# A change to a kernel

A Trainium2 kernel in raw Bass. Each change is traced through the code before it is run; then its result is given, and at the end why.

## The kernel

This version passes the check below. Parts that the changes do not touch are left out, as marked.

~~~python
from contextlib import ExitStack
import numpy as np
import concourse.bass as bass
from concourse import mybir
F32 = mybir.dt.float32
I32 = mybir.dt.int32
I16 = mybir.dt.int16
BF16 = mybir.dt.bfloat16
ALU = mybir.AluOpType
ACT = mybir.ActivationFunctionType
AX_X = mybir.AxisListType.X
P = 128
# ... lines 13 to 15 left out
TILES = -(-N // P)
# ... lines 17 to 77 left out
    def __init__(self, eng, sem, base=0, took=None):
        self.eng, self.sem, self.base, self.n, self.took = eng, sem, base, 0, took
# ... lines 80 to 90 left out
def build(nc, a, out):
# ... lines 92 to 94 left out
    with ctx:
        def sb(name, shape, dt=F32, where=ctx):
            return where.enter_context(nc.sbuf_tensor(name, shape, dt))
        t = {
            "rc": dram("rc_tab", (NP,)),
# ... lines 100 to 109 left out
        s = {
# ... lines 111 to 122 left out
            "ident": sb("ident", [P, P]),
# ... lines 124 to 159 left out
def broadcast(ap, shape, axis):
    return ap.unsqueeze(axis).broadcast_to(shape)
# ... lines 162 to 191 left out
def setup(nc, a, t, s):
    B = BODIES
    with ExitStack() as ctx:
        def sb(name, shape, dt=F32):
            return ctx.enter_context(nc.sbuf_tensor(name, shape, dt))
        sem = Semaphores(nc, ctx, "su_")
# ... lines 198 to 201 left out
        more_i, more, upto, before = sb("more_i", [P, B], I32), sb("more", [P, B]), sb("upto", [P, B]), sb("before", [P, B])
# ... lines 203 to 209 left out
        whole, through, late = sb("whole", [1, GROUPS - 1]), sb("through", [1, GROUPS - 1]), sb("late", [1, 2])
        spread = sb("spread", [P, 4, P])
        at_i = sb("at_i", [P, 1], I32)
        ps = ctx.enter_context(nc.psum_tensor("su_ps", [P, 512], F32))
# ... lines 214 to 233 left out
        def _(dve):
# ... lines 235 to 246 left out
            do.put(dve.tensor_scalar(s["ident"][:], s["iota"][:], part_f[:], None, ALU.is_equal))
# ... lines 248 to 277 left out
            for n in range(4):
                do.put(dve.tensor_scalar(spread[:, n], s["ident"][:], col[:, n:n + 1], None, ALU.mult))
# ... lines 280 to 309 left out
        sb = lambda n, shape: ctx.enter_context(nc.sbuf_tensor(f"{name}_ln_{n}", shape, F32))
        sem = lambda n: new_sem(f"ln_{n}")
# ... lines 312 to 328 left out
        for u in range(G):
            do.put(dve.bn_stats(self.stats[:, u], rows[u]))
        do.sync()
        dve.sem_inc(self.took, 1)
        for u in range(G):
            do.put(dve.bn_aggr(self.mv[:, u], self.stats[:, u]))
        do.sync()
        dve.tensor_scalar(self.var[:], self.mv[:, :, 1], 1e-5, None, ALU.add).then_inc(self.var_ready, 1)
        dve.wait_ge(self.std_ready, g + 1)
        do(dve.reciprocal(self.var[:], self.std[:]))
        dve.wait_ge(self.free, g + 1)
        for u in range(G):
            do.put(dve.tensor_scalar(out(g, u)[:, 0:D], rows[u], self.mv[:, u, 0:1], self.var[:, u:u + 1],
                                     ALU.subtract, ALU.mult))
        do.sync()
        if sumsq:
            for u in range(G):
                do(dve.tensor_tensor_reduce(out=self.junk[:], in0=out(g, u)[:, 0:D], in1=out(g, u)[:, 0:D],
                                            scale=1.0, scalar=0.0, op0=ALU.mult, op1=ALU.add,
                                            accum_out=out(g, u)[:, D:D + 1]))
        dve.sem_inc(self.ready, 1)
        assert do.n == per_group
def sage(nc, a, t, s):
    sage_first(nc, a, t, s)
    sage_second(nc, a, t, s)
def side_weights(sp, a, w1d, w2d, w_in):
    for h in range(2):
        half = slice(64 * h, 64 * h + 64)
        sp.dma_start(w1d[half, half], a["L2_gnn_W_fc1"]).then_inc(w_in, 16)
        for n, column in enumerate((2, 0, 1, 3)):
            sp.dma_start(w2d[half, P * h + 32 * n:P * h + 32 * n + 32],
                         a["L2_gnn_W_fc2"][:, 32 * column:32 * column + 32]).then_inc(w_in, 16)
def sage_first(nc, a, t, s):
    PRE = 4
    with ExitStack() as ctx:
        def sb(name, shape, dt=F32):
            return ctx.enter_context(nc.sbuf_tensor(f"s0_{name}", shape, dt))
        sem = Semaphores(nc, ctx, "s0_")
        ps = ctx.enter_context(nc.psum_tensor("s0_ps", [P, 8, 512], F32))
        agg, degs = sb("agg", [P, NT, P]), sb("degs", [P, NT])
        parted = sb("parted", [P, 2, P])
        rows = sb("rows", [P, SLOTS, D])
        onehot = sb("onehot", [P, U, P])
        halves = [onehot[:, u].bitcast(BF16).rearrange("p (n two) -> p n two", two=2)[:, :, 1] for u in range(U)]
        es = sb("es", [P, BUFS, SIDE])
        w1d = sb("w1d", [P, P])
        w2d = sb("w2d", [P, 2 * P])
        hT = sb("hT", [P, 2 * P])
        wrow = sb("wrow", [P, BUFS, WB, WW])
        wl, wr, bl = sb("wl", [P, HID]), sb("wr", [P, HID]), sb("bl", [1, HID])
        xT = sb("xT", [P, NP])
        h0 = sb("h0", [P, TILES, HID])
        rc, some = sb("rc", [P, TILES]), sb("some", [P, TILES])
        ea = sb("ea", [P, BUFS, SIDE16])
        eh = sb("eh", [P, P])
        erow = sb("erow", [P, BUFS, EB // P, EF])
        src8 = sb("src8", [P, BODIES, EB // P], I32)
        wep1 = sb("wep1", [P, 16])
        wep = sb("wep", [P, 8, 16])
        bep = sb("bep", [P, 1])
        wedge = sb("wedge", [P, D])
        atte = sb("atte", [P, D])
        wa1 = sb("wa1", [P, 4])
        wa = sb("wa", [P, 8, 4])
        hsum = sb("hsum", [P, G, HID])
        last_agg = sb("last_agg", [P, G, P])
        ystage = sb("ystage", [P, G, 3, HID], BF16)
        yrest = sb("yrest", [P, 3, HID])
        setup_in, w_in, edge_w_in = sem("setup_in"), sem("w_in"), sem("edge_w_in")
        w1d_zero, agg_zero, wa_own, wa_ready = sem("w1d_zero"), sem("agg_zero"), sem("wa_own"), sem("wa_ready")
        gathered = [sem(f"gathered{u}_") for u in range(SLOTS)]
        onehot_ready, step_done, added = sem("onehot_ready"), sem("step_done"), sem("added")
        x_src, x_own, x_free, took = sem("x_src"), sem("x_own"), sem("x_free"), sem("took")
        es_in = [sem(f"es_in{b}_") for b in range(BUFS)]
        ea_in = [sem(f"ea_in{b}_") for b in range(BUFS)]
        w_out = [sem(f"w_out{b}_") for b in range(BUFS)]
        erow_out = [sem(f"erow_out{b}_") for b in range(BUFS)]
        e4_ready = sem("e4_ready")
        h_psum, h_ready, w_psum, w_ready = sem("h_psum"), sem("h_ready"), sem("w_psum"), sem("w_ready")
        eh_psum, eh_ready, ae_psum, erow_ready = sem("eh_psum"), sem("eh_ready"), sem("ae_psum"), sem("erow_ready")
# ... lines 409 to 414 stand in the diff
        late_stored = [sem(f"late_stored{h}_") for h in range(2)]
        h0_out, lifted = sem("h0_out"), sem("lifted")
        numbers, numbered = ps[:, 6, 0:P], sem("numbered")
        block = ctx.enter_context(nc.Block(no_gpsimd_drain=True))
        N_SETUP = 16 * 4
        STATIC = GROUPS - 1
        part_of = lambda k: next(((g, k - READY[g]) for g in range(STATIC) if READY[g] <= k < READY[g] + G + 2), None)
        @block.sync
        def _(sp):
            for x in late_stored:
                sp.sem_inc(x, 16)
            for b in range(AHEAD):
                sp.dma_start(es[:, b], a["side64"][:, b * SIDE:(b + 1) * SIDE]).then_inc(es_in[b], 16)
            for tile, name in ((wep1, "W_ep"), (bep, "b_ep"), (wedge, "W_edge")):
                sp.dma_start(tile[:], a["eight_" + name]).then_inc(edge_w_in, 16)
            sp.dma_start(atte[:], a["L3_gnn_att_edge"].rearrange("h c -> (h c)").partition_broadcast(P)).then_inc(edge_w_in, 16)
            sp.dma_start(src8[:], a["src"][0:EBP].rearrange("(b p g) -> p b g", p=P, g=EB // P)).then_inc(edge_w_in, 16)
            for b in range(AHEAD):
                sp.dma_start(ea[:, b], a["side16"][:, b * SIDE16:(b + 1) * SIDE16]).then_inc(ea_in[b], 16)
            sp.wait_ge(w1d_zero, 2)
            side_weights(sp, a, w1d, w2d, w_in)
            sp.dma_start(wl[:], a["L0_gnn_Wl0"]).then_inc(setup_in, 16)
            sp.dma_start(wr[:], a["L0_gnn_Wr0"]).then_inc(setup_in, 16)
            sp.dma_start(bl[:], a["L0_gnn_bl0"].rearrange("(o n) -> o n", o=1)).then_inc(setup_in, 16)
            sp.dma_start(xT[:], a["xT"]).then_inc(setup_in, 16)
            h_rows = t["h0"].rearrange("(g u p) f -> g p u f", p=P, u=G)
            y_rows = t["ys"].rearrange("(g u p) f -> g p u f", p=P, u=G)
            for g in range(STATIC):
                for u in range(G):
# ... lines 444 to 452 stand in the diff
                    sp.wait_ge(staged, e * G + (STATIC * G + hi))
                    sp.sem_inc(took, 1)
                    sp.dma_start(y_rows[bass.ds(g, 1)].rearrange("o p u f -> (o p) u f")[:, lo:hi],
                                 ystage[:, lo:hi].rearrange("p u s d -> p u (s d)")).then_inc(late_stored[h], 16)
                    if h == 0:
                        sp.wait_ge(summed, e * G + (STATIC * G + G))
                        sp.sem_inc(took, 1)
                        sp.dma_start(h_rows[bass.ds(g, 1)].rearrange("o p u f -> (o p) u f"), hsum[:]).then_inc(h0_out, 16)
            for x in stored:
                sp.wait_ge(x, 16 * STATIC)
            for x in late_stored:
                sp.wait_ge(x, late_trips(sp, s) * 16 + 16)
                sp.sem_inc(took, 1)
            sp.wait_ge(h0_out, late_trips(sp, s) * 16 + 16 * STATIC)
            sp.sem_inc(took, 1)
            sp.wait_ge(rc_out, 16)
            for b in range(BUFS):
                sp.wait_ge(erow_out[b], 16 * len(range(b, BODIES, BUFS)))
                sp.wait_ge(ea_in[b], 16 * len(range(b, BODIES + AHEAD, BUFS)))
                sp.wait_ge(es_in[b], 16 * len(range(b, BODIES + AHEAD, BUFS)))
                sp.wait_ge(w_out[b], 16 * len(range(b, BODIES, BUFS)))
        @block.gpsimd
        def _(pool):
            for n in range(U * LAST):
                if n % 4 == 0 and n >= SLOTS:
                    pool.wait_ge(step_done, n + 4 - SLOTS)
                pool.indirect_dma_start(rows[:, n % SLOTS, :], None, a["x"],
                                        bass.IndirectOffsetOnAxis(ap=s["srcS"][:, n:n + 1], axis=0)).then_inc(gathered[n % SLOTS], 16)
            with pool.Fori(0, window_trips(pool, s)) as e:
                pool.wait_ge(x_src, e + 1)
                pool.sem_inc(took, 1)
                pool.wait_ge(x_free, e + 1)
                pool.sem_inc(took, 1)
                for u in range(U):
                    pool.indirect_dma_start(rows[:, U + u, :], None, a["x"],
                                            bass.IndirectOffsetOnAxis(ap=s["src8"][:, u:u + 1], axis=0)).then_inc(gathered[U + u], 16)
        @block.scalar
        def _(act):
            act.activation(agg[:].rearrange("p t n -> p (t n)"), s["ones"][:, 0:1].broadcast_to([P, NT * P]), ACT.Copy,
                           scale=0.0).then_inc(agg_zero, 1)
            act.activation(degs[:], s["ones"][:, 0:1].broadcast_to([P, NT]), ACT.Copy, scale=0.0).then_inc(agg_zero, 1)
            edge_blocks = t["edge"].rearrange("(b p k) -> b p k", p=P, k=EB // P * EF)
            def store_edges(k):
                h = k % BUFS
                act.wait_ge(src_ready, k + 1)
                act.wait_ge(erow_ready, k + 2)
                act.dma_start(edge_blocks[k], erow[:, h].rearrange("p g f -> p (g f)")).then_inc(erow_out[h], 16)
            def high(q, u):
                act.wait_ge(summed, G * q + (u + 1))
                if isinstance(q, int):
                    if q:
                        act.wait_ge(stored[u], 16 * q)
                elif u in (0, 4):
                    act.wait_ge(late_stored[u // 4], (q - STATIC) * 16 + 16)
                act.activation(ystage[:, u, 0], hsum[:, u], ACT.Relu).then_inc(hi_ready, 1)
            def middle(q, u):
                act.wait_ge(rest_ready, G * q + (u + 1))
                act.copy(ystage[:, u, 1], yrest[:, u % 3]).then_inc(mid_ready, 1)
            for k in range(BODIES):
                h, nxt = k % BUFS, (k + AHEAD) % BUFS
                act.wait_ge(h_psum, k + 1)
                act.activation(hT[:], ps[:, 5, 0:2 * P], ACT.Silu, scale=1.0 / 8).then_inc(h_ready, 1)
                act.wait_ge(w_psum, k + 1)
                if k >= BUFS:
                    act.wait_ge(w_out[h], 16 * (k // BUFS))
                act.activation(wrow[:, h, :, 0:D], ps[:, 7, :].rearrange("p (n d) -> p n d", n=WB), ACT.Copy,
                               scale=SILU_NORM / 8).then_inc(w_ready, 1)
                if PRE <= k < PRE + TILES:
                    act.wait_ge(pre_psum, k - PRE + 1)
                    act.copy(h0[:, k - PRE], ps[:, 5, HID:2 * HID]).then_inc(pre_ready, 1)
                act.wait_ge(w_ready, k + 2)
                act.wait_ge(e4_ready, k + 1)
                act.dma_start(t["w"][:, k * (WB * WW):(k + 1) * (WB * WW)],
                              wrow[:, h].rearrange("p n f -> p (n f)")).then_inc(w_out[h], 16)
                if k:
                    store_edges(k - 1)
                act.dma_start(ea[:, nxt], a["side16"][:, (k + AHEAD) * SIDE16:(k + AHEAD + 1) * SIDE16]).then_inc(ea_in[nxt], 16)
                act.dma_start(es[:, nxt], a["side64"][:, (k + AHEAD) * SIDE:(k + AHEAD + 1) * SIDE]).then_inc(es_in[nxt], 16)
                if part_of(k):
                    g, u = part_of(k)
                    if u < G:
                        high(g, u)
# ... lines 535 to 540 stand in the diff
                        high(e + STATIC, u)
                    if u:
                        middle(e + STATIC, u - 1)
        @block.tensor
        def _(pe):
            pe.wait_ge(wa_ready, 1)
            pe.wait_ge(w_in, 160)
            def step(bank, slot, u):
                pe.matmul(ps[:, bank, 0:P], rows[:, slot], onehot[:, u], start=(u == 0), stop=(u == U - 1))
                pe.matmul(ps[:, 2 + bank, 0:1], halves[u], s["ones_h"][:, 0:1], start=(u == 0), stop=(u == U - 1)).then_inc(step_done, 1)
            def steps(k, lo, hi):
                if k == LAST:
                    return
                for u in range(lo, hi):
                    n = U * k + u
                    slot = n % SLOTS
                    pe.wait_ge(gathered[slot], 16 * (n // SLOTS) + 16)
                    if u % 4 == 0:
                        pe.wait_ge(onehot_ready, 2 * k + u // 4 + 1)
                    if u == 0 and k >= 2:
                        pe.wait_ge(added, 4 * (k - 2) + 3)
                    step(k % 2, slot, u)
            for k in range(BODIES):
                h, i = k % BUFS, k // BUFS
                pe.wait_ge(es_in[h], 16 * i + 16)
                pe.wait_ge(h_ready, k + 1)
                if k > PRE:
                    pe.wait_ge(pre_ready, min(k - PRE, TILES))
                pe.matmul(ps[:, 5, 0:2 * P], w1d[:], es[:, h, 0:2 * P], start=True, stop=True).then_inc(h_psum, 1)
                steps(k, 0, 4)
                pe.wait_ge(ea_in[h], 16 * i + 16)
                pe.wait_ge(eh_ready, k + 1)
                pe.wait_ge(erow_ready, k + 1)
                if part_of(k) and part_of(k)[1] < G:
                    g, u = part_of(k)
                    pe.wait_ge(added, 4 * READY[g])
                    pe.matmul(ps[:, 4, HID:2 * HID], agg[:, g * G + u], wl[:], start=True, stop=True).then_inc(dense_ready, 1)
                    pe.wait_ge(summed, G * g + u + 1)
                pe.matmul(ps[:, 4, 0:P], wep[:].rearrange("p n f -> p (n f)"), ea[:, h, 0:P], start=True,
                          stop=True).then_inc(eh_psum, 1)
                pe.wait_ge(h_ready, k + 2)
                pe.wait_ge(w_ready, k + 1)
                for n in range(2):
                    last = pe.matmul(ps[:, 7, 2 * n * P:(2 * n + 2) * P], hT[:, n * P:(n + 1) * P], w2d[:],
                                     start=True, stop=True)
                last.then_inc(w_psum, 1)
                if PRE <= k < PRE + TILES:
                    if k == PRE:
                        pe.wait_ge(setup_in, N_SETUP)
                    n = k - PRE
                    pe.matmul(ps[:, 5, HID:2 * HID], xT[:, n * P:(n + 1) * P], wr[:], start=True, stop=False)
                    pe.matmul(ps[:, 5, HID:2 * HID], s["ones"][0:1, :], bl[:], start=False, stop=True).then_inc(pre_psum, 1)
                steps(k, 4, 6)
                pe.wait_ge(eh_ready, k + 2)
                pe.matmul(ps[:, 4, P:P + 32], eh[:], wa[:].rearrange("p n f -> p (n f)"), start=True,
                          stop=True).then_inc(ae_psum, 1)
                steps(k, 6, 8)
            with pe.Fori(0, window_trips(pe, s)) as e:
                pe.wait_ge(added, 4 * e + (4 * (LAST - 1) + 3))
                for u in range(U):
                    slot = U + u
                    pe.wait_ge(gathered[slot], 16 * e + 16 * (len(range(slot, U * LAST, SLOTS)) + 1))
# ... lines 603 to 608 stand in the diff
                    pe.wait_ge(summed, G * e + (G * STATIC + u - 3))
                    pe.matmul(ps[:, u % 4, 0:HID], last_agg[:, u], wl[:], start=True, stop=True).then_inc(dense_ready, 1)
        @block.vector
        def _(dve):
            dve.memset(w1d[:], 0.0).then_inc(w1d_zero, 1)
            dve.memset(w2d[:], 0.0).then_inc(w1d_zero, 1)
            dve.sem_inc(h_ready, 1)
            dve.sem_inc(w_ready, 1)
            dve.sem_inc(eh_ready, 1)
            dve.sem_inc(erow_ready, 1)
            def one_hots(b):
                if b >= 2:
                    dve.wait_ge(step_done, 4 * b - 4)
                one_hot(dve, numbers, onehot, s["dstM"][:, 4 * b:4 * b + 4], b % 2).then_inc(onehot_ready, 1)
            dve.tensor_copy(numbers, s["iota"][:]).then_inc(numbered, 1)
            dve.wait_ge(numbered, 1)
            one_hots(0)
            one_hots(1)
            dve.wait_ge(edge_w_in, 16 * 5)
            do = Chain(dve, wa_own)
            do(dve.tensor_tensor(wedge[:], wedge[:], atte[:], ALU.mult))
            do(dve.tensor_reduce(wa1[:], wedge[:].rearrange("p (h c) -> p h c", h=4), AX_X, ALU.add))
            do(dve.tensor_tensor(wep[:], broadcast(wep1[:], [P, 8, 16], 1), broadcast(s["eighth"][:], [P, 8, 16], 2), ALU.mult))
            dve.tensor_tensor(wa[:], broadcast(wa1[:], [P, 8, 4], 1), broadcast(s["eighth"][:], [P, 8, 4], 2),
                              ALU.mult).then_inc(wa_ready, 1)
            dve.wait_ge(agg_zero, 2)
            def add(tile, col, bank, before):
                dve.wait_ge(added, before)
                both = degs[:, bass.ds(tile, 2)]
                dve.scalar_tensor_tensor(both, s["side"][:, col].rearrange("p o j -> p (o j)"), ps[:, 2 + bank, 0:1], both,
                                         ALU.mult, ALU.add).then_inc(added, 1)
                for j, op in enumerate((ALU.is_ge, ALU.is_lt)):
                    dve.scalar_tensor_tensor(parted[:, j], s["iota"][:], s["rem"][:, col], ps[:, bank, 0:P], op,
                                             ALU.mult).then_inc(added, 1)
                dve.wait_ge(added, before + 3)
                into = agg[:, bass.ds(tile, 2)]
                dve.tensor_tensor(into, into, parted[:], ALU.add).then_inc(added, 1)
            def sum_up(q, u, n, dense):
                dve.wait_ge(dense_ready, G * q + (u + 1))
                if not isinstance(q, int) or q:
                    dve.wait_ge(h0_out, 16 * q)
                dve.scalar_tensor_tensor(hsum[:, u], dense, rc[:, n], h0[:, n].rearrange("p o d -> p (o d)"), ALU.mult,
                                         ALU.add).then_inc(summed, 1)
            def rest(q, u):
                dve.wait_ge(hi_ready, G * q + (u + 1))
                if not isinstance(q, int) or G * q + u > 2:
                    dve.wait_ge(staged, G * q + (u - 2))
                dve.scalar_tensor_tensor(yrest[:, u % 3], hsum[:, u], 0.0, ystage[:, u, 0], ALU.max, ALU.subtract).then_inc(rest_ready, 1)
            def low(q, u):
                dve.wait_ge(mid_ready, G * q + (u + 1))
                dve.tensor_tensor(ystage[:, u, 2], yrest[:, u % 3], ystage[:, u, 1], ALU.subtract).then_inc(staged, 1)
            def reciprocals(cols):
                do.put(dve.tensor_scalar(some[:, cols], degs[:, cols], 1.0, None, ALU.min))
                do(dve.tensor_scalar(rc[:, cols], degs[:, cols], 1.0, None, ALU.max))
                do(dve.reciprocal(rc[:, cols], rc[:, cols]))
                do(dve.tensor_tensor(rc[:, cols], rc[:, cols], some[:, cols], ALU.mult))
            def side(k):
                h, i = k % BUFS, k // BUFS
                if part_of(k):
                    g, u = part_of(k)
                    if u == 0:
                        dve.wait_ge(added, 4 * READY[g])
                        dve.wait_ge(pre_ready, G * g + G)
                        reciprocals(slice(g * G, g * G + G))
                    if u < G:
                        sum_up(g, u, slice(g * G + u, g * G + u + 1), ps[:, 4, HID:2 * HID])
                dve.wait_ge(eh_psum, k + 1)
                dve.tensor_scalar(eh[:], ps[:, 4, 0:P], bep[:, 0:1], 0.0, ALU.add, ALU.max).then_inc(eh_ready, 1)
                dve.wait_ge(es_in[h], 16 * i + 16)
                if i:
                    dve.wait_ge(w_out[h], 16 * i)
                dve.tensor_copy(wrow[:, h, :, D:WW],
                                es[:, h, 2 * P:SIDE].rearrange("p (n f) -> p n f", n=WB)).then_inc(e4_ready, 1)
                if part_of(k):
                    g, u = part_of(k)
                    if 1 <= u <= G:
                        rest(g, u - 1)
                    if u >= 2:
                        low(g, u - 2)
            def scores(k):
# ... lines 689 to 725 left out
            dve.sem_inc(rc_ready, 1)
# ... lines 727 to 737 left out
def sage_second(nc, a, t, s):
    PAIRS = -(-TILES // 2)
    QUADS4 = -(-TILES // 4)
    with ExitStack() as ctx:
        def sb(name, shape, dt=F32):
            return ctx.enter_context(nc.sbuf_tensor(f"s1_{name}", shape, dt))
        sem = Semaphores(nc, ctx, "s1_")
        ps = ctx.enter_context(nc.psum_tensor("s1_ps", [P, 8, 512], F32))
# ... lines 746 to 823 left out
        def _(sp):
# ... lines 825 to 834 left out
            sp.dma_start(s["sval"][:, :, 3:4], a["attr"].rearrange("(t p) o -> p t o", p=P),
                         allow_slow_non_contiguous=True).then_inc(attr_in, 16)
            sp.dma_start(wl[:], a["L0_gnn_Wl1"].rearrange("(k p) n -> p k n", p=P)).then_inc(setup_in, 16)
            sp.dma_start(wr[:], a["L0_gnn_Wr1"].rearrange("(k p) n -> p k n", p=P)).then_inc(setup_in, 16)
            for n, name in enumerate(("bl1", "g1", "b1", "g0", "b0")):
                sp.dma_start(vecs[:, n], a["L0_gnn_" + name].rearrange("(f p) -> p f", p=P),
                             allow_slow_non_contiguous=True).then_inc(setup_in, 16)
            sp.dma_start(wp[:], a["L0_gnn_Wp"].rearrange("(k p) n -> p k n", p=P)).then_inc(setup_in, 16)
            sp.dma_start(bp[:], a["L0_gnn_bp"].rearrange("(o n) -> o n", o=1)).then_inc(setup_in, 16)
            sp.dma_start(rcb[:], t["rc"].partition_broadcast(P)).then_inc(setup_in, 16)
# ... lines 845 to 891 left out
        def _(act):
            act.activation(agg[:].rearrange("p f n -> p (f n)"), s["ones"][:, 0:1].broadcast_to([P, 2 * NT * P]), ACT.Copy,
                           scale=0.0).then_inc(agg_zero, 1)
            for k in range(BODIES):
# ... lines 896 to 912 left out
                if k >= OWN and (k - OWN) % 2 == 0 and j < 2 * NCH:
                    c, f = j // 2, j % 2
                    act.wait_ge(pre_psum, j + 1)
                    if f == 0:
                        act.copy(half0, ps[:, 6, 0:CH]).then_inc(pre_ready, 1)
                    else:
                        act.copy(yT[:, 1, chunk(c)], ps[:, 6, 0:CH]).then_inc(pre_ready, 1)
                        act.wait_ge(pre_ready, j)
                        act.copy(yT[:, 0, chunk(c)], half0)
# ... lines 922 to 940 left out
        def _(pe):
# ... lines 942 to 961 left out
            def turn_pair(j):
                pe.wait_ge(yT_ready, j)
                for m in range(2):
                    n = 2 * j + m
                    if n < TILES:
                        pe.wait_ge(hin_in[n % 4], 16 * (n // 4) + 16)
                        for f in range(2):
                            last = pe.transpose(ps[:, 6, 256 * f + P * m:256 * f + P * m + P], hin[:, n % 4, half(f)], s["ident"][:])
# ... lines 970 to 1343 left out
def moebius(nc, a, t, s):
    EPS = 1e-7
    NC = len(CHUNKS)
    with ExitStack() as ctx:
        def sb(name, shape, dt=F32):
            return ctx.enter_context(nc.sbuf_tensor(f"mb_{name}", shape, dt))
        sem = Semaphores(nc, ctx, "mb_")
# ... lines 1351 to 1358 left out
        ps = ctx.enter_context(nc.psum_tensor("mb_ps", [P, 8, 512], F32))
        copied = lambda i, many: ps[:, i % 4, 0:many * D].rearrange("p (u d) -> p u d", d=D)
        scaled = lambda i, many: ps[:, 4 + i % 4, 0:many * D].rearrange("p (u d) -> p u d", d=D)
        after = lambda p, i: ON[p][i + 1] if i + 1 < len(ON[p]) else NC
        prod = sb("prod", [P, 3, 2, 4, D])
        junk = prod[:].rearrange("p a b w d -> p (a b w) d")
        both = sb("both", [P, 2, TILES])
# ... lines 1366 to 1403 left out
        def _(sp):
# ... lines 1405 to 1409 left out
            for d in range(3):
                sp.dma_start(m1[32 + d:P:3, 32 + 32 * d:64 + 32 * d], a["L2_gnn_W_l1_1"]).then_inc(w_in, 16)
                sp.dma_start(m1[32 + d:P:3, P + 32 + d:2 * P:3], a["L2_gnn_W_sc1"],
                             allow_slow_non_contiguous=True).then_inc(w_in, 16)
# ... lines 1414 to 1455 left out
        def _(act):
            with act.Fori(0, span_count(act, s)) as c:
                act.wait_ge(src_ready, c + 1)
                act.sem_inc(took, 1)
                for r in range(2):
                    act.copy(idx[:, r, :], s["span_src"][:, :, r]).then_inc(idx_ready[r], 1)
                turns, before = [], turns_before(act, s)
                for p, lo, hi in phases(act, s, turns):
                    with act.Fori(lo, hi) as e:
                        b = group_turn(p, 0, e, turns)
                        for r in range(2):
                            for i, k in enumerate(ON[p]):
# ... lines 1468 to 1472 left out
                                act.copy(copied(i, hi_ - lo_), rows[:, r, lo_:hi_, 0:D]).then_inc(copied_ready, after(p, i) - k)
                            for first, lo_, hi_ in windows(p):
                                ins = act.copy(idx[:, r, lo_:hi_],
# ... lines 1476 to 1513 left out
            def features(g):
                for u in range(G):
# ... lines 1516 to 1520 left out
                    act.copy(stage[:, g % RING * G + u, 2 * D:FW], own[:, P:2 * P]).then_inc(row_ready, 1)
# ... lines 1522 to 1533 left out
        def _(pe):
            pe.wait_ge(w_in, 16 * 8)
            def turn(g):
                for u in range(G):
# ... lines 1538 to 1540 left out
                    last = pe.transpose(ps[:, 2 * (g % 2) + u // 4, P * (u % 4):P * (u % 4) + P],
                                        stage[:, g % RING * G + u, D:2 * D], s["ident"][:])
# ... lines 1543 to 1556 left out
        def _(dve):
# ... lines 1558 to 1567 left out
            def turn(turns, p, e, b, r):
# ... lines 1569 to 1577 left out
                for c, k in enumerate(ON[p]):
# ... lines 1579 to 1583 left out
                    dve.tensor_tensor(prod[:, c % 3, :, 0:hi - lo], copied(c, hi - lo).unsqueeze(1).broadcast_to(wide), xf[:, :, lo:hi, 0:D],
# ... lines 1585 to 1628 left out
                do.put(dve.tensor_tensor(cz1[:, :, at:to], cz[:, :, at:to], ap.unsqueeze(1).broadcast_to([P, 2, T]), ALU.mult))
                do.sync()
                dve.scalar_tensor_tensor(cz2[:, :, at:to], bm[:, :, at:to], -1.0, nb.unsqueeze(1).broadcast_to([P, 2, T]),
# ... lines 1632 to 1743 left out
def equivariant(nc, a, t, s):
    MC = 320
    with ExitStack() as ctx:
        def sb(name, shape, dt=F32):
            return ctx.enter_context(nc.sbuf_tensor(f"eq_{name}", shape, dt))
        sem = Semaphores(nc, ctx, "eq_")
        ps = ctx.enter_context(nc.psum_tensor("eq_ps", [P, 8, 512], F32))
# ... lines 1751 to 1792 left out
        def _(sp):
# ... lines 1794 to 1797 left out
            sp.dma_start(attr[:].unsqueeze(2), a["attr"].rearrange("(t p) o -> p t o", p=P),
                         allow_slow_non_contiguous=True).then_inc(x_in, 16)
# ... lines 1800 to 1802 left out
            for d in range(3):
# ... lines 1804 to 1806 left out
                sp.dma_start(m2[at - 32:at, 1, 32 + d:D:3], a["L2_gnn_W_l2_C1"],
                             allow_slow_non_contiguous=True).then_inc(w_in, 16)
                n, at = ((1, 96), (2, 64), (2, 96))[d]
                sp.dma_start(m2[at:at + 32, n, 32 + d:D:3], a["L2_gnn_W_l2_D1"],
                             allow_slow_non_contiguous=True).then_inc(w_in, 16)
# ... lines 1812 to 1924 left out
        def _(pe):
# ... lines 1926 to 1930 left out
            def turn(g, u, block):
# ... lines 1932 to 1935 left out
                for k in range(3):
                    last = pe.transpose(ps[:, 4 + u % 2, k * P:(k + 1) * P], block(u, min(k * P, MC - P)), s["ident"][:])
# ... lines 1938 to 1948 left out
            def turn_x(g, h):
# ... lines 1950 to 1955 left out
                for u in range(4 * h, min(4 * h + 4, G)):
                    last = pe.transpose(ps[:, 4 + h, P * (u % 4):P * (u % 4) + P], hx[:, u, HW:HR], s["ident"][:])
# ... lines 1958 to 2019 left out
        def _(dve):
# ... lines 2021 to 2030 left out
            def message(r):
# ... lines 2032 to 2036 left out
                dve.tensor_tensor(mm[:, :, P:P + 96].rearrange(by, w=32), p4[:, :, 1:4, 0],
                                  f4[:, :, 0].unsqueeze(2).broadcast_to(wide), ALU.mult)
                dve.tensor_tensor(mm[:, :, P + 96:MC].rearrange(by, w=32), p4[:, :, 0, 0].unsqueeze(2).broadcast_to(wide),
# ... lines 2040 to 2226 left out
def gat(nc, a, t, s, out):
    NEG = 0.2
    heads, cols = 4, D // 4
    with ExitStack() as ctx:
        def sb(name, shape, dt=F32):
            return ctx.enter_context(nc.sbuf_tensor(f"gt_{name}", shape, dt))
        sem = Semaphores(nc, ctx, "gt_")
        ps = ctx.enter_context(nc.psum_tensor("gt_ps", [P, 8, 512], F32))
# ... lines 2235 to 2396 left out
        def _(dve):
# ... lines 2398 to 2406 left out
            def turn(turns, before, p, e, b, r):
# ... lines 2408 to 2412 left out
                valid4 = valid[:, at:to].unsqueeze(2).broadcast_to(four)
# ... lines 2414 to 2427 left out
                for (first, lo, hi), edge in zip(spans, aek):
                    dve.tensor_tensor(ae[:, lo:hi], edge, valid[:, lo:hi].unsqueeze(2).broadcast_to([P, hi - lo, heads]), ALU.mult)
                do(dve.scalar_tensor_tensor(al, al, NEG, al, ALU.mult, ALU.max))
                do(dve.tensor_tensor(sc, al, limit_[:, at:to].unsqueeze(2).broadcast_to(four), ALU.min))
# ... lines 2432 to 2446 left out
                for i, c, lo, hi in runs:
                    wide = [P, hi - lo, heads, cols]
                    mine = acc[:, lo:hi].rearrange(by_head, c=cols)
                    dve.tensor_tensor(mine, ex[:, 0, lo:hi].unsqueeze(3).broadcast_to(wide), mine, ALU.mult)
                    if i >= 2:
                        dve.wait_ge(do.sem, added[i - 2])
                    dve.tensor_tensor(weights(i, hi - lo).rearrange("p (u h c) -> p u h c", h=heads, c=cols),
                                      ex[:, 1, lo:hi].unsqueeze(3).broadcast_to(wide),
# ... lines 2455 to 2461 left out
            def opening(do, k):
# ... lines 2463 to 2468 left out
                do(dve.tensor_tensor(y, ae_sum[:, mine], rdeg[:, mine].unsqueeze(2).broadcast_to(four), ALU.mult))
# ... lines 2470 to 2485 left out
            def join(do, k):
# ... lines 2487 to 2490 left out
                slope = lambda n: slopes[e][:, n, 0:many].unsqueeze(3).broadcast_to(wide)
# ... lines 2492 to 2513 left out
            def again(do, k):
# ... lines 2515 to 2517 left out
                row = lambda x: x.unsqueeze(1).broadcast_to([P, many, D])
# ... lines 2519 to 2602 left out
~~~

## The check

Each version is built for the chip and then run in the instruction-level simulator with its race detector on. The run must end, and the outputs must be finite and agree with the reference within bounds. A version can fail by a data race, a semaphore race, a deadlock, NaN or inf, wrong values, a read of memory that it has not written, or a refusal by the build. The simulator fills memory that was never written with NaN and refuses most reads of bytes that still belong to an earlier tile.

## Change 1, to the kernel above

~~~diff
--- before.py
+++ after.py
@@ -409,6 +409,8 @@
         src_ready = sem("src_ready")
         pre_psum, pre_ready = sem("pre_psum"), sem("pre_ready")
         rc_own, rc_ready, rc_out = sem("rc_own"), sem("rc_ready"), sem("rc_out")
+        rc_turned, rc_lifted = sem("rc_turned"), sem("rc_lifted")
+        rc_rows = sb("rc_rows", [TILES, P])
         dense_ready, summed, hi_ready, rest_ready, mid_ready, staged = (
             sem("dense_ready"), sem("summed"), sem("hi_ready"), sem("rest_ready"), sem("mid_ready"), sem("staged"))
         stored = [sem(f"stored{u}_") for u in range(G)]
@@ -444,9 +446,8 @@
                     sp.wait_ge(staged, g * G + u + 1)
                     sp.dma_start(y_rows[g][:, u], ystage[:, u].rearrange("p s d -> p (s d)")).then_inc(stored[u], 16)
                 sp.dma_start(h_rows[g], hsum[:]).then_inc(h0_out, 16)
-            sp.wait_ge(rc_ready, 1)
-            sp.dma_start(t["rc"].rearrange("(t p o) -> p t o", p=P, o=1), rc[:].unsqueeze(2),
-                         allow_slow_non_contiguous=True).then_inc(rc_out, 16)
+            sp.wait_ge(rc_lifted, 1)
+            sp.dma_start(t["rc"].rearrange("(t p) -> t p", p=P), rc_rows[:]).then_inc(rc_out, 16)
             with sp.Fori(0, late_trips(sp, s)) as e:
                 g = late_group(sp, s, e)
                 for h, (lo, hi) in enumerate(((0, 4), (4, G))):
@@ -535,6 +536,8 @@
                     if 1 <= u <= G:
                         middle(g, u - 1)
             store_edges(BODIES - 1)
+            act.wait_ge(rc_turned, 1)
+            act.copy(rc_rows[:], ps[0:TILES, 7, 0:P]).then_inc(rc_lifted, 1)
             with act.Fori(0, late_trips(act, s)) as e:
                 for u in range(G + 1):
                     if u < G:
@@ -603,6 +606,8 @@
                     if u % 4 == 0:
                         pe.wait_ge(onehot_ready, 2 * e + (2 * LAST + u // 4 + 1))
                     step(LAST % 2, slot, u)
+            pe.wait_ge(rc_ready, 1)
+            pe.transpose(ps[0:TILES, 7, 0:P], rc[:], s["ident"][:]).then_inc(rc_turned, 1)
             with pe.Fori(0, late_trips(pe, s)) as e:
                 pe.wait_ge(lifted, e + 1)
                 for u in range(G):
~~~

### Trace

1. Hunks in order.
 - Adds semaphores `rc_turned`, `rc_lifted` and SBUF `rc_rows` [TILES, P], F32, 512 bytes per partition.
 - SP: the strided store of `rc` behind `rc_ready` becomes a row store of `rc_rows` behind `rc_lifted` ≥ 1.
 - ACT: after `store_edges(BODIES - 1)`, waits `rc_turned` and copies `ps[0:TILES, 7, 0:P]` to `rc_rows`.
 - PE: after the window loop, waits `rc_ready` and transposes `rc` into bank 7.

2. Shapes. `rc` is [P, TILES], so the transpose contracts 128 partitions and gives [TILES, P], 512 bytes of one 2 KiB bank. `s["ident"]` is F32 [P, P], like `rc`. TILES must be at most 128. `h0`, `agg` and `xT` each take about TILES * 512 bytes per partition; at 129 tiles the three need about 198,000 bytes before `rows`, `erow` and the rest, so a larger TILES would hardly have fitted. Legal.

3. Layout. Old DRAM element t*128+p came from `rc[p, t]`. Now row t of `rc_rows` holds `rc[p, t]` at column p, and `"(t p) -> t p"` puts it at t*128+p. The values match. Could NaN from one column spread through the identity product? `degs` is zeroed, and `reciprocals` clamps with max 1.0 before the reciprocal, so its entries are finite.

4. Who writes before each new read? PE reads `rc` behind `rc_ready` ≥ 1, raised by `dve.sem_inc(rc_ready, 1)`; the lines just before it are left out, but the old SP read used the same signal. ACT reads bank 7 after `rc_turned`, attached to the transpose itself. SP reads `rc_rows` after `rc_lifted`, attached to the copy. SP still waits `rc_out` ≥ 16 before its block ends. These three links hold.

5. Is there a cycle? PE waits for DVE's `rc_ready` before its late loop; ACT waits for PE; SP waits for ACT. SP already waited on `rc_ready` before its own late loop, and DVE's late `sum_up` needs `h0_out` from that loop on later trips. So `rc_ready` comes ahead of DVE's late work, as far as the printed lines show. No cycle is visible.

6. Who else uses bank 7? PE writes all 512 columns in each body: `pe.matmul(ps[:, 7, 2 * n * P:...])`, then `w_psum`. ACT reads `ps[:, 7, :]` into `wrow` and raises `w_ready`. DVE gave `w_ready` one initial count, so body k's read brings it to k+2. PE guards each rewrite with `pe.wait_ge(w_ready, k + 1)`. For k=0 that is 1; for k=1 it is 2, after read 0; for k=BODIES-1 it is BODIES, after read BODIES-2.

7. The transpose is one more rewrite. Its guard should cover the read of body BODIES-1, which is `w_ready` = BODIES+1. PE's only added wait is `rc_ready`. Does another path carry that read to PE? After the last `w_psum`, PE waits on `gathered`, `onehot_ready`, `eh_ready` and `added`. `eh_ready` comes from DVE after `eh_psum`, without ACT's last copy. The window loop adds only `added`, `gathered` and `onehot_ready`.

8. Does `rc_ready` imply it through DVE? DVE's printed waits on ACT signals are `agg_zero`, `pre_ready`, `hi_ready`, `mid_ready` and `w_out`. In `side(k)`, `w_out[h]` ≥ 16*i covers body k-BUFS. `rest(g, u-1)` takes `high` from body k-1, and `low(g, u-2)` takes `middle` from body k-1 too. At k=BODIES-1 none reaches that body's `wrow` read. ACT issues nothing in the window phase that could carry it. Lines 689 to 725, holding `scores` and DVE's window loop, are left out; Pool's `x_src` and `x_free` producers are not printed either.

9. ACT's own wait on `rc_turned` stands after its last bank 7 read, but it orders ACT behind PE, not PE behind ACT. The Trainium skill's PSUM page says a TensorE write and a ScalarE read on one bank × quadrant at once is a collision and that software must guard by bank. Here columns 0:P of quadrants starting at 0 overlap outright.

10. Other neighbours: the late matmuls use banks 0 to 3 and `numbers` uses bank 6, so ACT's `rc_rows` copy meets no writer on bank 7. `rc_rows` is written once. Space grows by 512 bytes; the total cannot be formed.

11. Weighing: values, shapes and progress hold. The open edge is the last `wrow` read of bank 7 against the transpose, with no printed wait of BODIES+1 on `w_ready` or equivalent. In time the window loop probably separates them, but an ordering detector would report the pair unless unseen lines supply the edge. A data race is the forecast.

Verdict before the run: it fails with a data race (chance of passing: 36 in 100).

### Result

The version failed with a data race.

~~~text
PsumBankConflict: PSUM bank conflict (core 0): PE WRITE(s0_ps) and the earlier Activation READ(s0_ps) both use PSUM bank 7, partitions 0-31, and nothing orders them: the earlier instruction is Activation instruction #754 and engine PE is only synchronized with Activation instructions through #753.
Prior Instruction I-4811 : ACT Activation wait:S[s0_w_out3_]>=400 out=[dt.float32@s0_wrow_set+1584:[[2112, 128], [132, 4], [1, 128]]] in=[dt.float32@s0_ps_set+3584:[[4096, 128], [1, 512]], 0, 0.209875, 0] func=ActivationFunctionType.Copy  update:S[s0_w_ready]++1
Current Instruction I-9410 :  PE Matmult wait:S[s0_rc_ready]>=1 out=[dt.float32@s0_ps_set+3584:[[4096, 49], [1, 128]]] in=[dt.float32@ident_set:[[128, 128], [1, 128]], dt.float32@s0_rc_set:[[49, 128], [1, 49]]] start_tensor_calc=True stop_tensor_calc=True is_transpose=True tile_size=(128, 64) tile_position=(0, 0)  update:S[s0_rc_turned]++1
~~~

## Trying a fix

Steps 6 and 7 of the trace found this fault. Instruction #754 is the last `wrow` read of `ps[:, 7, :]`; its `w_ready` increment brings the count to BODIES+1. PE knows Activation only through #753, since the transpose waits on `rc_ready` alone. It needs `w_ready` ≥ BODIES+1.

~~~diff
--- before.py
+++ after.py
@@ -607,4 +607,5 @@
                         pe.wait_ge(onehot_ready, 2 * e + (2 * LAST + u // 4 + 1))
                     step(LAST % 2, slot, u)
+            pe.wait_ge(w_ready, BODIES + 1)
             pe.wait_ge(rc_ready, 1)
             pe.transpose(ps[0:TILES, 7, 0:P], rc[:], s["ident"][:]).then_inc(rc_turned, 1)
~~~

`w_ready` gets one count from DVE and BODIES from ACT, so the wait completes only after the last `wrow` read of bank 7. ACT raises that last count before it waits for `rc_turned`, so no cycle arises, and no memory is added. The remaining risk is an ordering fault on `rc` or `rc_rows` hidden behind this one, resting on the left-out lines before `rc_ready`. The old store relied on the same signal, so a pass is likely. Chance of passing: 91 in 100.

The patched version passed the check.

The run confirms that `pe.wait_ge(w_ready, BODIES + 1)` supplies the missing order and that no further fault follows; the patched version was not run on a chip. The patch cures the fault and keeps the whole change. It gives up only a transpose that starts before the last `wrow` read ends. A DVE wait for the same count before `dve.sem_inc(rc_ready, 1)` would be another place.

## Why change 1 failed

The deciding rule is on the Trainium skill's PSUM page: two engines on one bank and quadrant need an order. By that page a real overlap on a chip raises `PSUM_COLLISION` and mostly gives the reader wrong data. Whether the two would meet after the window loop was not run. Before the change PE wrote bank 7 only in the bodies, each time behind `pe.wait_ge(w_ready, k + 1)`, and nothing rewrote it after the last read.

The trace in hindsight. The forecast was right, and steps 6 and 7 decided it. Step 2 says `h0`, `agg` and `xT` "each take about TILES * 512 bytes"; HID is not printed, and `h0` takes TILES * HID * 4, so its 198,000 total was a guess. The message shows TILES = 49, which closes the shape doubt. Step 8's "ACT issues nothing in the window phase" is too strong: `store_edges(BODIES - 1)` follows the last read on ACT and raises `erow_out`, and the DMAs that ACT issues at the end of the last body, behind `act.wait_ge(w_ready, k + 2)`, raise `w_out`, `ea_in` and `es_in` after it. Whether DVE waits on any of those last counts is left out. Step 8's list of DVE waits also omits `es_in`, which ACT's DMAs raise too; the printed wait in `side(k)` covers only a DMA issued AHEAD bodies earlier, so the conclusion stands. The message settles that no unseen line supplied the edge, and the patched version passed with that edge added on PE.

To carry over. When a late instruction reuses a PSUM bank from a loop, compute the semaphore value that the loop's last reader gives. Look for a wait of at least that value on the writing engine, or on an engine whose later signal the writing engine waits for. A signal from a third engine covers, of other engines' work, only what it waited for first.
